# A change to a kernel

A Trainium2 kernel in raw Bass. Each change is traced through the code before it is run; then its result is given, and at the end why.

## The inputs

The reference program's inputs, by name, type and shape:

~~~text
L0_attn_x: float32 [8, 512, 128]
L0_attn_Wd_q_w: float32 [128, 64]
L0_attn_Wd_q_b: float32 [64]
L0_attn_Wu_q_w: float32 [64, 128]
L0_attn_Wu_q_b: float32 [128]
L0_attn_Wq_r_w: float32 [64, 128]
L0_attn_Wq_r_b: float32 [128]
L0_attn_Wk_r_w: float32 [128, 128]
L0_attn_Wk_r_b: float32 [128]
L0_attn_Wd_kv_w: float32 [128, 64]
L0_attn_Wd_kv_b: float32 [64]
L0_attn_Wu_k_w: float32 [64, 128]
L0_attn_Wu_k_b: float32 [128]
L0_attn_Wu_v_w: float32 [64, 128]
L0_attn_Wu_v_b: float32 [128]
L0_attn_Wo_w: float32 [128, 128]
L0_attn_Wo_b: float32 [128]
L0_ffn_W_r: float32 [128, 128]
L0_ffn_W_k: float32 [128, 128]
L0_ffn_W_v: float32 [128, 128]
L0_ffn_mu_r: float32 [128]
L0_ffn_mu_k: float32 [128]
~~~

## The kernel

This version passes the check below. Parts that the changes do not touch are left out, as marked.

~~~python
from contextlib import ExitStack
import concourse.bass as bass
from concourse import mybir
F32 = mybir.dt.float32
BF16 = mybir.dt.bfloat16
ACT = mybir.ActivationFunctionType
ALU = mybir.AluOpType
AX_X = mybir.AxisListType.X
P = 128
B, S, D = 8, 512, 128
H = 16
HD = D // H
DL = 64
T = S // P
UNITS = 4
HPU = H // UNITS
STEPS = 8
SPB = UNITS * STEPS
LEAD = 12
PAIRS = H // 2
GROUP = 64
RUNS = ((0, 3), (1, 2), (2, 1))
PRODUCTS = sum(n for _, n in RUNS)
ROWS = PRODUCTS * HD
ROWS_MAX = ROWS + 3
VW = 32
EPS = 1e-5
SCALE = 1.0 / float(H + DL + DL) ** 0.5
DMA = 16
DOWN, KROPE, KROPE_ROT, OUT, FFN_R, FFN_K, FFN_V, IDENT = range(8)
UP, QROPE, QROPE_ROT = range(3)
UP_V = 1
B_DOWN, B_UQ, B_QR, B_QR_ROT, B_UK, B_KR, B_KR_ROT, MU_R, MU_K, OMU_R, OMU_K = range(11)
STACKS = 2 * len(RUNS)
def head_of(u, j):
    return PAIRS * (j % 2) + 2 * u + j // 2
def build(nc, x, w_sq_dram, w_lat_dram, cols_dram, rows_dram, trig_dram, ident_dram, out):
    x_view = x.rearrange("b (t p) c -> b p t c", p=P)
    out_view = out.rearrange("b (t p) c -> b p t c", p=P)
    with ExitStack() as ctx:
        def sb(name, shape, dt=F32):
            return ctx.enter_context(nc.sbuf_tensor(name, shape, dt))
        def psum(name, shape, dt=F32):
            return ctx.enter_context(nc.psum_tensor(name, shape, dt))
        def sem(name):
            return ctx.enter_context(nc.semaphore(name))
        w_sq = sb("w_sq", [P, 8, P])
        w_lat = sb("w_lat", [P, 3, P])
# ... lines 49 to 55 left out
        mean_var = sb("mean_var", [P, T, 2])
        var_eps = sb("var_eps", [P, T])
        rstd = sb("rstd", [P, T])
        xn = sb("xn", [P, T, D])
        xT = sb("xT", [P, 1 + S])
        latT = sb("latT", [P, S])
        rot_c = {n: sb(f"{n}_rot_c", [P, S]) for n in "qk"}
        rot_s = {n: sb(f"{n}_rot_s", [P, S]) for n in "qk"}
        rot = {n: sb(f"{n}_rot", [P, S]) for n in "qk"}
        full = {n: sb(f"{n}_full", [P, S]) for n in "qk"}
        rest = {n: sb(f"{n}_rest", [P, S]) for n in "qk"}
        parts = {n: sb(f"{n}_parts", [P, 3, S], BF16) for n in "qk"}
        q_stack = [sb(f"q_stack{i}", [P, PAIRS, S], BF16) for i in range(2)]
        k_stack = [sb(f"k_stack{i}", [P, PAIRS, S], BF16) for i in range(2)]
        vals = [sb(f"vals{i}", [P, T, H, VW]) for i in range(2)]
        probs = sb("probs", [P, STEPS, 2, S])
        neg_max = [sb(f"neg_max{i}", [P, 2, 8]) for i in range(2)]
        max_rest = sb("max_rest", [P, 2, 8])
        max_cols = sb("max_cols", [P, P], BF16)
        max_parts = max_cols[:, 0:48].rearrange("p (g k c) -> p g k c", g=2, k=3)
        zeros = sb("zeros", [P, 2, 8])
        max_rows = [sb(f"max_rows{i}", [48, P], BF16) for i in range(2)]
        pv = [sb(f"pv{i}", [P, S]) for i in range(2)]
        num = sb("num", [P, S])
        den = sb("den", [P, S])
        rden = sb("rden", [P, S])
        attnT = sb("attnT", [P, S])
        mix_a = {n: sb(f"mix_a_{n}", [P, S]) for n in "rk"}
        mix_b = {n: sb(f"mix_b_{n}", [P, S]) for n in "rk"}
        mixed = {n: sb(f"mixed_{n}", [P, S]) for n in "rk"}
        gate = sb("gate", [P, T, D])
        relu = sb("relu", [P, S])
        relu_sq = sb("relu_sq", [P, S])
        gated = sb("gated", [P, T, D])
        x_bias = sb("x_bias", [P, T, D])
        base = [sb(f"base{i}", [P, T, D]) for i in range(2)]
        y = sb("y", [P, T, D])
        ps_max = [psum(f"ps_max{g}", [P, S]) for g in range(2)]
        ps_exp = [psum(f"ps_exp{i}", [P, 2, S]) for i in range(2)]
        ps_pv = psum("ps_pv", [P, S])
        ps_misc = psum("ps_misc", [P, S])
        ps_misc_bf = ps_misc[:, :].bitcast(BF16)
        ps_tok = ps_misc[:, :].rearrange("p (t c) -> p t c", t=T)
        spills = {n: nc.dram_tensor(f"{n}_spill", (3, HD, H, S), BF16, kind="Internal").ap() for n in "qk"}
        consts_in = sem("consts_in")
        fills = sem("fills")
        fills_dve = sem("fills_dve")
        omu_ready = sem("omu_ready")
        x_landed = sem("x_landed")
        stats_ready = sem("stats_ready")
        mv_ready = sem("mv_ready")
        var_ready = sem("var_ready")
        rstd_ready = sem("rstd_ready")
        xn_ready = sem("xn_ready")
        JOBS = ("xT", "k_cos", "k_sin", "lat", "k_lin", "q_cos", "q_sin", "q_lin", "vals",
                "ffn_r", "ffn_k", "ffn_v", "out", "max")
        ready = {n: sem(f"{n}_ready") for n in JOBS}
        taken = {n: sem(f"{n}_taken") for n in JOBS}
        rot_ready = {n: sem(f"{n}_rot_ready") for n in "qk"}
# ... lines 115 to 118 left out
        spilled = {n: sem(f"{n}_spilled") for n in "qk"}
        stacked = {n: sem(f"{n}_stacked") for n in "qk"}
        mix_half = sem("mix_half")
        mixed_ready = {n: sem(f"mixed_{n}_ready") for n in "rk"}
        relu_sq_ready = sem("relu_sq_ready")
        x_bias_ready = sem("x_bias_ready")
        base_ready = sem("base_ready")
        raw_scores = [sem(f"raw_scores{g}") for g in range(2)]
        row_max = [sem(f"row_max{g}") for g in range(2)]
        max_split = sem("max_split")
        max_parts_ready = sem("max_parts_ready")
        max_stacked = [sem(f"max_stacked{i}") for i in range(2)]
        scores_ready = sem("scores_ready")
        probs_ready = sem("probs_ready")
# ... lines 133 to 139 left out
        def batches(eng, body):
            body(0, 0)
            with eng.Fori(0, (B - 2) // 2) as i:
                body(2 * i + 1, 1)
                body(2 * i + 2, 0)
            body(B - 1, 1)
        def first(b):
            return isinstance(b, int) and b == 0
        def last(b):
            return isinstance(b, int) and b == B - 1
        @block.sync
        def _(sp):
            def value(count):
                if not isinstance(count, int):
                    sp.compute_val(count)
                return count
            def load_x(n, par):
                sp.dma_start(x_in[par][:, :, :], x_view[n]).then_inc(x_landed, DMA)
            def spill(name, n):
                copies_read = value(STACKS * DMA * n)
                sp.wait_ge(part2_ready[name], n + 1)
                if not (isinstance(n, int) and n == 0):
                    sp.wait_ge(stacked[name], copies_read)
                for part in range(3):
                    sp.dma_start(spills[name][part].rearrange("d h q -> h d q"),
                                 parts[name][:, part, :]).then_inc(spilled[name], DMA)
            def stack(name, n, par):
                scores_read = value(SPB * (n - 1))
                sp.wait_ge(spilled[name], 3 * DMA * (n + 1))
                if not (isinstance(n, int) and n < 2):
                    sp.wait_ge(scores_ready, scores_read)
                dst = (q_stack if name == "q" else k_stack)[par]
                for g in range(2):
                    at = GROUP * g
                    for q_part, count in RUNS:
                        heads = spills[name][:, :, PAIRS * g:PAIRS * (g + 1), :]
                        if name == "q":
                            src = heads[q_part:q_part + 1].to_broadcast([count, HD, PAIRS, S])
                        else:
                            src = heads[0:count]
                        sp.dma_start(dst[at:at + HD * count, :, :], src).then_inc(stacked[name], DMA)
                        at += HD * count
            def stack_max(unit, u, par, x_read=None):
                sp.wait_ge(taken["max"], unit + 1)
                if x_read is not None:
                    sp.wait_ge(x_bias_ready, x_read)
                for g in range(2):
                    at = GROUP * g + ROWS
                    sp.dma_start(q_stack[par][at:at + 3, 2 * u:2 * u + 2, :],
                                 max_rows[u % 2][24 * g:24 * g + 24, :]).then_inc(max_stacked[u % 2], DMA)
            def gather(unit, u, b):
                sp.wait_ge(pv_taken, unit + 1)
                if u == 0 and not first(b):
                    sp.wait_ge(attn_ready, b)
                for j in range(HPU):
                    at, r = HD * head_of(u, j), VW * j
                    sp.dma_start(num[at:at + HD, :], pv[u % 2][r:r + HD, :]).then_inc(pv_gathered[u % 2], DMA)
                    sp.dma_start(den[at:at + HD, :], pv[u % 2][r + HD:r + 2 * HD, :]).then_inc(pv_gathered[u % 2], DMA)
            def store(b):
                sp.wait_ge(taken["out"], b + 1)
                sp.dma_start(out_view[b], y[:, :, :]).then_inc(stored, DMA)
            def body(b, par):
                for s in range(SPB):
                    u = s // STEPS
                    if s == 0 and not last(b):
                        load_x(b + 1, 1 - par)
                    if s % STEPS == 3 and not (u == 0 and first(b)):
                        v = (u - 1) % UNITS
                        gather(UNITS * b + u - 1, v, b if u else b - 1)
                    if s % STEPS == 6:
                        nxt = u + 1
# ... lines 211 to 223 left out
                    if s == 17 and not first(b):
                        store(b - 1)
            sp.dma_start(x_in[0][:, :, :], x_view[0]).then_inc(x_landed, DMA)
            sp.dma_start(w_sq[:, :, :], w_sq_dram).then_inc(consts_in, DMA)
            sp.dma_start(cols[:, 0:9], cols_dram).then_inc(consts_in, DMA)
            sp.dma_start(trig[:, :, :], trig_dram).then_inc(consts_in, DMA)
            sp.dma_start(w_lat[:, :, :], w_lat_dram).then_inc(consts_in, DMA)
            sp.dma_start(rows[:, :, :], rows_dram).then_inc(consts_in, DMA)
            sp.dma_start(ident_bf[:, :], ident_dram).then_inc(consts_in, DMA)
            sp.wait_ge(fills, 3)
            for name in "kq":
                spill(name, 0)
# ... lines 236 to 239 left out
            store(B - 1)
            sp.wait_ge(stored, DMA * B)
        CONSTS = 6 * DMA
        @block.tensor
        def _(pe):
            mm = nc.tensor.matmul
            def project(job, w, rhs):
                mm(ps_misc[:, :], w, rhs, start=True, stop=True).then_inc(ready[job], 1)
            def transpose_x(n):
                pe.wait_ge(xn_ready, n + 1)
                if not (isinstance(n, int) and n == 0):
                    pe.wait_ge(taken["max"], UNITS * (n - 1) + 2)
                for t in range(T):
                    last_mm = nc.tensor.transpose(ps_tok[:, t, :], xn[:, t, :], w_sq[:, IDENT, :])
                last_mm.then_inc(ready["xT"], 1)
            def k_cos(n):
                pe.wait_ge(taken["xT"], n + 1)
                project("k_cos", w_sq[:, KROPE, :], xT[:, 1:1 + S])
            def k_sin(n):
                pe.wait_ge(taken["k_cos"], n + 1)
                project("k_sin", w_sq[:, KROPE_ROT, :], xT[:, 1:1 + S])
            def latents(n):
                pe.wait_ge(taken["k_sin"], n + 1)
                project("lat", w_sq[:, DOWN, :], xT[:, 1:1 + S])
            def k_lin(n):
                pe.wait_ge(taken["lat"], n + 1)
                project("k_lin", w_lat[DL:P, UP, :], latT[DL:P, :])
            def q_cos(n):
                pe.wait_ge(taken["k_lin"], n + 1)
                project("q_cos", w_lat[0:DL, QROPE, :], latT[0:DL, :])
            def q_sin(n):
                pe.wait_ge(taken["q_cos"], n + 1)
                project("q_sin", w_lat[0:DL, QROPE_ROT, :], latT[0:DL, :])
            def q_lin(n):
                pe.wait_ge(taken["q_sin"], n + 1)
                project("q_lin", w_lat[0:DL, UP, :], latT[0:DL, :])
            def values(n):
                pe.wait_ge(taken["q_lin"], n + 1)
                for t in range(T):
                    last_mm = mm(ps_tok[:, t, :], latT[DL:P, t * P:(t + 1) * P], w_lat[DL:P, UP_V, :],
                                 start=True, stop=True)
                last_mm.then_inc(ready["vals"], 1)
            def ffn_r(n, before):
                pe.wait_ge(*before)
                pe.wait_ge(mixed_ready["r"], n + 1)
                for t in range(T):
                    last_mm = mm(ps_tok[:, t, :], mixed["r"][:, t * P:(t + 1) * P], w_sq[:, FFN_R, :],
                                 start=True, stop=True)
                last_mm.then_inc(ready["ffn_r"], 1)
            def ffn_k(n):
                pe.wait_ge(taken["ffn_r"], n + 1)
                pe.wait_ge(mixed_ready["k"], n + 1)
                project("ffn_k", w_sq[:, FFN_K, :], mixed["k"][:, :])
            def ffn_v(n):
                pe.wait_ge(taken["ffn_k"], n + 1)
                pe.wait_ge(relu_sq_ready, n + 1)
                for t in range(T):
                    last_mm = mm(ps_tok[:, t, :], relu_sq[:, t * P:(t + 1) * P], w_sq[:, FFN_V, :],
                                 start=True, stop=True)
                last_mm.then_inc(ready["ffn_v"], 1)
            def transpose_max(unit, before):
                pe.wait_ge(*before)
                pe.wait_ge(max_parts_ready, unit + 1)
                nc.tensor.transpose(ps_misc_bf[:, 0:P], max_cols[:, :], ident_bf[:, :]).then_inc(ready["max"], 1)
            def out_projection(b, before):
                pe.wait_ge(*before)
                pe.wait_ge(attn_ready, b + 1)
                for t in range(T):
                    last_mm = mm(ps_tok[:, t, :], attnT[:, t * P:(t + 1) * P], w_sq[:, OUT, :],
                                 start=True, stop=True)
                last_mm.then_inc(ready["out"], 1)
            def scores_for_max(b, par, r, g):
                pair, qt = r // T, r % T
                if r == 0 and g == 0:
                    pe.wait_ge(stacked["k"], STACKS * DMA * (b + 1))
                    pe.wait_ge(stacked["q"], STACKS * DMA * (b + 1))
                if not (first(b) and r == 0):
                    pe.wait_ge(row_max[g], SPB * b + r)
                at = slice(GROUP * g, GROUP * g + ROWS)
                mm(ps_max[g][:, :], q_stack[par][at, pair, qt * P:(qt + 1) * P], k_stack[par][at, pair, :],
                   start=True, stop=True).then_inc(raw_scores[g], 1)
            def scores_for_exp(b, par, s):
                u, kt, pp = s // STEPS, s % STEPS // 2, s % 2
                pair = 2 * u + pp
                if s % STEPS == 0:
                    pe.wait_ge(max_stacked[u % 2], 2 * DMA * (UNITS // 2 * b + u // 2 + 1))
                if not (first(b) and s < 2):
                    pe.wait_ge(probs_ready, SPB * b + s - 1)
                for g in range(2):
                    at = slice(GROUP * g, GROUP * g + ROWS_MAX)
                    last_mm = mm(ps_exp[s % 2][:, g, :], k_stack[par][at, pair, kt * P:(kt + 1) * P],
                                 q_stack[par][at, pair, :], start=True, stop=True)
                last_mm.then_inc(scores_ready, 1)
            def probs_values(b, par, u, kt):
                pe.wait_ge(probs_ready, SPB * b + STEPS * u + 2 * kt + 2)
                if kt == 0 and not (first(b) and u == 0):
                    pe.wait_ge(pv_taken, UNITS * b + u)
                for j in range(HPU):
                    last_mm = mm(ps_pv[VW * j:VW * (j + 1), :], vals[par][:, kt, head_of(u, j), :],
                                 probs[:, 2 * kt + j // 2, j % 2, :], start=kt == 0, stop=kt == T - 1)
                last_mm.then_inc(pv_done, 1)
            def ahead(b, par, s, g):
                r = s + LEAD
                if r < SPB:
                    scores_for_max(b, par, r, g)
                elif not last(b):
                    scores_for_max(b + 1, 1 - par, r - SPB, g)
            def body(b, par):
                n, more = b + 1, not last(b)
                for s in range(SPB):
                    u = s // STEPS
# ... lines 351 to 359 left out
                    if s == 5:
                        transpose_max(UNITS * b + 1, (taken["max"], UNITS * b + 1))
                    if more:
                        if s == 5:
# ... lines 364 to 397 left out
            pe.wait_ge(consts_in, CONSTS)
            pe.wait_ge(fills, 3)
            transpose_x(0)
            k_cos(0)
# ... lines 402 to 419 left out
            probs_values(B - 1, 1, UNITS - 1, T - 1)
            out_projection(B - 1, (taken["max"], UNITS * B))
        @block.scalar
        def _(act):
            activation = nc.scalar.activation
            def take_xT(n):
                act.wait_ge(ready["xT"], n + 1)
                if not (isinstance(n, int) and n == 0):
                    act.wait_ge(ready["lat"], n)
                    act.wait_ge(mixed_ready["k"], n)
                activation(xT[:, 1:1 + S], ps_misc[:, :], ACT.Copy).then_inc(taken["xT"], 1)
            def take_latents(n):
                act.wait_ge(ready["lat"], n + 1)
                if not (isinstance(n, int) and n == 0):
                    act.wait_ge(ready["vals"], n)
                activation(latT[:, :], ps_misc[:, :], ACT.Identity,
                           bias=cols[:, B_DOWN:B_DOWN + 1]).then_inc(taken["lat"], 1)
            def part0(name, n):
                act.wait_ge(taken[f"{name}_lin"], n + 1)
                if not (isinstance(n, int) and n == 0):
                    act.wait_ge(stacked[name], STACKS * DMA * n)
                activation(parts[name][:, 0, :], full[name][:, :], ACT.Copy).then_inc(part0_ready[name], 1)
            def part1(name, n):
                act.wait_ge(rest_ready[name], n + 1)
                activation(parts[name][:, 1, :], rest[name][:, :], ACT.Copy).then_inc(part1_ready[name], 1)
            def take_max(b, u):
                act.wait_ge(ready["max"], UNITS * b + u + 1)
                if not (first(b) and u < 2):
                    act.wait_ge(max_stacked[u % 2], 2 * DMA * (UNITS // 2 * b + u // 2))
                activation(max_rows[u % 2][:, :], ps_misc_bf[0:48, 0:P], ACT.Copy).then_inc(taken["max"], 1)
            def take_ffn_r(n):
                act.wait_ge(ready["ffn_r"], n + 1)
                if not (isinstance(n, int) and n == 0):
                    act.wait_ge(taken["ffn_v"], n)
                activation(gate[:, :, :], ps_tok, ACT.Tanh, scale=0.5).then_inc(taken["ffn_r"], 1)
            def take_ffn_k(n):
                act.wait_ge(ready["ffn_k"], n + 1)
                if not (isinstance(n, int) and n == 0):
                    act.wait_ge(relu_sq_ready, n)
                activation(relu[:, :], ps_misc[:, :], ACT.Relu).then_inc(taken["ffn_k"], 1)
            def softmax_exp(b, s):
                act.wait_ge(scores_ready, SPB * b + s + 1)
                if not (first(b) and s < STEPS):
                    act.wait_ge(pv_done, T * (UNITS * b + s // STEPS - 1) + s % STEPS // 2 + 1)
                activation(probs[:, s % STEPS, :, :], ps_exp[s % 2][:, :, :], ACT.Exp,
                           scale=SCALE).then_inc(probs_ready, 1)
            def take_pv(b, u):
                act.wait_ge(pv_done, T * (UNITS * b + u + 1))
                if not (first(b) and u < 2):
                    act.wait_ge(pv_gathered[u % 2], 2 * HPU * DMA * (UNITS // 2 * b + u // 2))
                activation(pv[u % 2][:, :], ps_pv[:, :], ACT.Copy).then_inc(pv_taken, 1)
            def body(b, par):
                n, more = b + 1, not last(b)
                for s in range(SPB):
# ... lines 474 to 481 left out
                    if more:
# ... lines 483 to 496 left out
                        if s == 17:
                            take_ffn_k(n)
            act.wait_ge(consts_in, CONSTS)
            take_xT(0)
            take_latents(0)
# ... lines 502 to 511 left out
        def _(dve):
            vec = nc.vector
            def layer_norm_stats(n, par):
                dve.wait_ge(x_landed, DMA * (n + 1))
                for t in range(T):
                    last_op = vec.bn_stats(stats[:, t, :], x_in[par][:, t, :])
                last_op.then_inc(stats_ready, 1)
            def mean_variance(n):
                for t in range(T):
                    last_op = vec.bn_aggr(mean_var[:, t, :], stats[:, t, :])
                last_op.then_inc(mv_ready, 1)
                dve.wait_ge(mv_ready, n + 1)
                vec.tensor_scalar(var_eps[:, :], mean_var[:, :, 1], EPS, None, ALU.add).then_inc(var_ready, 1)
            def layer_norm(n, par):
                dve.wait_ge(rstd_ready, n + 1)
                if not (isinstance(n, int) and n == 0):
                    dve.wait_ge(ready["xT"], n)
                for t in range(T):
                    last_op = vec.tensor_scalar(xn[:, t, :], x_in[par][:, t, :], mean_var[:, t, 0:1],
                                                rstd[:, t:t + 1], ALU.subtract, ALU.mult)
                last_op.then_inc(xn_ready, 1)
            def rope_half(name, which, n):
                job = f"{name}_{which}"
                dve.wait_ge(ready[job], n + 1)
                if not (isinstance(n, int) and n == 0):
                    dve.wait_ge(rot_ready[name], n)
                bias = {"q_cos": B_QR, "q_sin": B_QR_ROT, "k_cos": B_KR, "k_sin": B_KR_ROT}[job]
                dst = (rot_c if which == "cos" else rot_s)[name]
                vec.scalar_tensor_tensor(dst[:, :], ps_misc[:, :], cols[:, bias:bias + 1],
                                         trig[:, 0 if which == "cos" else 1, :],
                                         ALU.add, ALU.mult).then_inc(taken[job], 1)
            def add_linear(name, n):
                dve.wait_ge(ready[f"{name}_lin"], n + 1)
                dve.wait_ge(rot_ready[name], n + 1)
                if not (isinstance(n, int) and n == 0):
                    dve.wait_ge(rest_ready[name], n)
                bias = B_UQ if name == "q" else B_UK
                vec.scalar_tensor_tensor(full[name][:, :], ps_misc[:, :], cols[:, bias:bias + 1],
                                         rot[name][:, :], ALU.add, ALU.add).then_inc(taken[f"{name}_lin"], 1)
            def take_values(n, par):
                dve.wait_ge(ready["vals"], n + 1)
                if not (isinstance(n, int) and n < 2):
                    dve.wait_ge(pv_done, T * UNITS * (n - 1))
                for t in range(T):
                    last_op = vec.tensor_tensor(vals[par][:, t, :, 0:HD],
                                                ps_tok[:, t, :].rearrange("p (h d) -> p h d", d=HD),
                                                rows[:, 0, :].rearrange("p (h d) -> p h d", d=HD), ALU.add)
                last_op.then_inc(taken["vals"], 1)
            def take_ffn_v(n):
                dve.wait_ge(ready["ffn_v"], n + 1)
                dve.wait_ge(taken["ffn_r"], n + 1)
                if not (isinstance(n, int) and n == 0):
                    dve.wait_ge(base_ready, n)
                vec.scalar_tensor_tensor(gated[:, :, :], gate[:, :, :], 1.0, ps_tok,
                                         ALU.add, ALU.mult).then_inc(taken["ffn_v"], 1)
            def normalise(b):
                for gathered in pv_gathered:
                    dve.wait_ge(gathered, HPU * DMA * UNITS * (b + 1))
                vec.reciprocal(rden[:, :], den[:, :]).then_inc(rden_ready, 1)
                dve.wait_ge(rden_ready, b + 1)
                if not first(b):
                    dve.wait_ge(ready["out"], b)
                vec.tensor_tensor(attnT[:, :], num[:, :], rden[:, :], ALU.mult).then_inc(attn_ready, 1)
            def finish(b, par):
                dve.wait_ge(ready["out"], b + 1)
                dve.wait_ge(base_ready, b + 1)
                if not first(b):
                    dve.wait_ge(stored, DMA * b)
                vec.tensor_tensor(y[:, :, :], ps_tok, base[par][:, :, :], ALU.add).then_inc(taken["out"], 1)
            def reduce_rows(b, r, g):
                unit, c = r // STEPS, r % STEPS
                dve.wait_ge(raw_scores[g], SPB * b + r + 1)
                if c == 0 and g == 0 and not (first(b) and unit < 2):
                    dve.wait_ge(max_parts_ready, UNITS * b + unit - 1)
                vec.tensor_reduce(neg_max[unit % 2][:, g, c:c + 1], ps_max[g][:, :], AX_X, ALU.max,
                                  negate=True).then_inc(row_max[g], 1)
            def ahead(b, s, g):
                r = s + LEAD
                if r < SPB:
                    reduce_rows(b, r, g)
                elif not last(b):
                    reduce_rows(b + 1, r - SPB, g)
            def body(b, par):
                n, more = b + 1, not last(b)
                for s in range(SPB):
                    ahead(b, s, 0)
                    if more and s == 3:
# ... lines 599 to 630 left out
            vec.memset(half[:, :], -0.5)
            vec.memset(xT[:, 0:1], 0.0).then_inc(fills, 1)
            dve.wait_ge(consts_in, CONSTS)
            vec.tensor_scalar(cols[:, OMU_R:OMU_K + 1], cols[:, MU_R:MU_K + 1], -1.0, 1.0,
                              ALU.mult, ALU.add).then_inc(omu_ready, 1)
            vec.tensor_scalar(w_sq[:, FFN_V, :], w_sq[:, FFN_V, :], 0.5, None, ALU.mult).then_inc(fills, 1)
            layer_norm_stats(0, 0)
            dve.wait_ge(stats_ready, 1)
# ... lines 639 to 655 left out
        def _(pool):
            gp = nc.gpsimd
            def inverse_std(n):
                pool.wait_ge(var_ready, n + 1)
                gp.tensor_tensor(rstd[:, :], var_eps[:, :], half[:, :], ALU.pow).then_inc(rstd_ready, 1)
            def add_halves(name, n):
                pool.wait_ge(taken[f"{name}_sin"], n + 1)
                if not (isinstance(n, int) and n == 0):
                    pool.wait_ge(taken[f"{name}_lin"], n)
                gp.tensor_tensor(rot[name][:, :], rot_c[name][:, :], rot_s[name][:, :],
                                 ALU.add).then_inc(rot_ready[name], 1)
            def rest_after_part0(name, n):
                pool.wait_ge(part0_ready[name], n + 1)
                gp.tensor_tensor(rest[name][:, :], full[name][:, :], parts[name][:, 0, :],
                                 ALU.subtract).then_inc(rest_ready[name], 1)
            def part2(name, n):
                pool.wait_ge(part1_ready[name], n + 1)
                gp.tensor_tensor(parts[name][:, 2, :], rest[name][:, :], parts[name][:, 1, :],
                                 ALU.subtract).then_inc(part2_ready[name], 1)
            def split_max(unit, u):
                for g in range(2):
                    pool.wait_ge(row_max[g], STEPS * (unit + 1))
                if not (isinstance(unit, int) and unit == 0):
                    pool.wait_ge(ready["max"], unit)
                src = neg_max[u % 2]
                gp.tensor_tensor(max_parts[:, :, 0, :], src[:, :, :], zeros[:, :, :],
                                 ALU.add).then_inc(max_split, 1)
                pool.wait_ge(max_split, 3 * unit + 1)
                gp.tensor_tensor(max_rest[:, :, :], src[:, :, :], max_parts[:, :, 0, :],
                                 ALU.subtract).then_inc(max_split, 1)
                pool.wait_ge(max_split, 3 * unit + 2)
                gp.tensor_tensor(max_parts[:, :, 1, :], max_rest[:, :, :], zeros[:, :, :],
                                 ALU.add).then_inc(max_split, 1)
                pool.wait_ge(max_split, 3 * unit + 3)
                gp.tensor_tensor(max_parts[:, :, 2, :], max_rest[:, :, :], max_parts[:, :, 1, :],
                                 ALU.subtract).then_inc(max_parts_ready, 1)
            def mix(name, n):
                mu, omu = (MU_R, OMU_R) if name == "r" else (MU_K, OMU_K)
                gp.tensor_scalar(mix_a[name][:, :], xT[:, 1:1 + S], cols[:, mu:mu + 1], None, ALU.mult)
                gp.tensor_scalar(mix_b[name][:, :], xT[:, 0:S], cols[:, omu:omu + 1], None,
                                 ALU.mult).then_inc(mix_half, 1)
                pool.wait_ge(mix_half, 2 * n + (1 if name == "r" else 2))
                if not (isinstance(n, int) and n == 0):
                    pool.wait_ge(ready[f"ffn_{name}"], n)
                gp.tensor_tensor(mixed[name][:, :], mix_a[name][:, :], mix_b[name][:, :],
                                 ALU.add).then_inc(mixed_ready[name], 1)
            def square(n):
                pool.wait_ge(taken["ffn_k"], n + 1)
                if not (isinstance(n, int) and n == 0):
                    pool.wait_ge(ready["ffn_v"], n)
                gp.tensor_tensor(relu_sq[:, :], relu[:, :], relu[:, :], ALU.mult).then_inc(relu_sq_ready, 1)
            def residual(n, par):
                for t in range(T):
                    last_op = gp.tensor_tensor(x_bias[:, t, :], x_in[par][:, t, :], rows[:, 1, :], ALU.add)
                last_op.then_inc(x_bias_ready, 1)
            def add_gated(n, par):
                pool.wait_ge(taken["ffn_v"], n + 1)
                pool.wait_ge(x_bias_ready, n + 1)
                if not (isinstance(n, int) and n < 2):
                    pool.wait_ge(taken["out"], n - 1)
                gp.tensor_tensor(base[par][:, :, :], x_bias[:, :, :], gated[:, :, :],
                                 ALU.add).then_inc(base_ready, 1)
            def body(b, par):
# ... lines 719 to 732 left out
                            add_halves("q", n)
                        if s == 13:
                            rest_after_part0("q", n)
                        if s == 14:
                            part2("q", n)
                            mix("r", n)
                            mix("k", n)
                        if s == 17:
                            square(n)
                            residual(n, 1 - par)
                        if s == 19:
                            add_gated(n, 1 - par)
            for buf in k_stack:
                gp.memset(buf[:, :, :], 1.0)
            gp.memset(max_cols[:, :], 0.0)
            gp.memset(zeros[:, :, :], 0.0).then_inc(fills, 1)
            pool.wait_ge(fills, 3)
            inverse_std(0)
            add_halves("k", 0)
            rest_after_part0("k", 0)
            part2("k", 0)
            add_halves("q", 0)
            rest_after_part0("q", 0)
            part2("q", 0)
            pool.wait_ge(omu_ready, 1)
            mix("r", 0)
            mix("k", 0)
            square(0)
            residual(0, 0)
            add_gated(0, 0)
            split_max(0, 0)
            batches(pool, body)
def kernel(**inputs):
    import numpy as np
    import ml_dtypes
    import concourse.bacc as bacc
    from concourse.bass_utils import run_bass_kernel_spmd
    g = {k[3:]: np.asarray(v) for k, v in inputs.items()}
    swap = np.arange(D).reshape(-1, 2)[:, ::-1].ravel()
    def w(name):
        return g[name]
    w_sq = np.stack([
        np.concatenate([w("attn_Wd_q_w"), w("attn_Wd_kv_w")], axis=1),
        w("attn_Wk_r_w"), w("attn_Wk_r_w")[:, swap], w("attn_Wo_w"),
        w("ffn_W_r").T, w("ffn_W_k").T, w("ffn_W_v").T, np.eye(D, dtype=np.float32),
    ], axis=1)
    w_lat = np.stack([
        np.concatenate([w("attn_Wu_q_w"), w("attn_Wu_k_w")], axis=0),
        np.concatenate([w("attn_Wq_r_w"), w("attn_Wu_v_w")], axis=0),
        np.concatenate([w("attn_Wq_r_w")[:, swap], np.zeros((DL, D), np.float32)], axis=0),
    ], axis=1)
    cols = np.stack([
        np.concatenate([w("attn_Wd_q_b"), w("attn_Wd_kv_b")]),
        w("attn_Wu_q_b"), w("attn_Wq_r_b"), w("attn_Wq_r_b")[swap],
        w("attn_Wu_k_b"), w("attn_Wk_r_b"), w("attn_Wk_r_b")[swap],
        w("ffn_mu_r"), w("ffn_mu_k"),
    ], axis=1)
    rows = np.stack([np.broadcast_to(w("attn_Wu_v_b"), (P, D)), np.broadcast_to(w("attn_Wo_b"), (P, D))], axis=1)
    theta = (np.float32(10000.0) ** (np.float32(-2.0) * np.arange(D // 2, dtype=np.float32))
             / np.float32(D // 2)).astype(np.float32)
    angle = (np.arange(S, dtype=np.float32)[None, :] * np.repeat(theta, 2)[:, None]).astype(np.float32)
    sign = np.where(np.arange(D) % 2 == 0, -1.0, 1.0).astype(np.float32)[:, None]
    trig = np.stack([np.cos(angle), np.sin(angle) * sign], axis=1).astype(np.float32)
    arrays = {
        "x_dram": g["attn_x"], "w_sq_dram": w_sq, "w_lat_dram": w_lat, "cols_dram": cols,
        "rows_dram": rows, "trig_dram": trig, "ident_dram": np.eye(P).astype(ml_dtypes.bfloat16),
    }
    arrays = {k: np.ascontiguousarray(v) for k, v in arrays.items()}
    nc = bacc.Bacc("TRN2", target_bir_lowering=False, num_devices=1)
    args = [nc.dram_tensor(k, v.shape, mybir.dt.from_np(v.dtype), kind="ExternalInput").ap()
            for k, v in arrays.items()]
    out = nc.dram_tensor("out_dram", (B, S, D), F32, kind="ExternalOutput").ap()
    build(nc, *args, out)
    r = run_bass_kernel_spmd(nc, [arrays], core_ids=[0])
    return r.results[0]["out_dram"]
~~~

## The check

Each version is built for the chip and then run in the instruction-level simulator with its race detector on. The run must end, and the outputs must be finite and agree with the reference within bounds. A version can fail by a data race, a semaphore race, a deadlock, NaN or inf, wrong values, a read of memory that it has not written, or a refusal by the build. The simulator fills memory that was never written with NaN and refuses most reads of bytes that still belong to an earlier tile. The race detector takes semaphore waits and drains, with what follows from them, as order. Queue order serves between TensorE's matmuls and transposes, except in the row-tile case below; on another engine it does not order a compute instruction's write after an earlier compute instruction's read, whatever the distance. It also counts as data races, when nothing orders them, two engines on one PSUM bank and 32-partition quadrant, reads included; two matmuls from different row tiles of one tiling mode into one bank and quadrant; and two Pool instructions in which different Q7 cores both read or both write the same 16 partitions, the cores being counted from each operand's start partition. A wait on an engine's compute instruction covers its earlier compute instructions. Most reads of SBUF or PSUM bytes last written under another tensor's name are refused, padding included.

## Change 1, to the kernel above

~~~diff
--- before.py
+++ after.py
@@ -1,5 +1,6 @@
 from contextlib import ExitStack
 import concourse.bass as bass
+import numpy as np
 from concourse import mybir
 F32 = mybir.dt.float32
 BF16 = mybir.dt.bfloat16
@@ -17,23 +18,22 @@
 STEPS = 8
 SPB = UNITS * STEPS
 LEAD = 12
-PAIRS = H // 2
-GROUP = 64
 RUNS = ((0, 3), (1, 2), (2, 1))
 PRODUCTS = sum(n for _, n in RUNS)
-ROWS = PRODUCTS * HD
-ROWS_MAX = ROWS + 3
+USED = PRODUCTS * HD
+ROWS = 96
+MAX_AT = ROWS
 VW = 32
 EPS = 1e-5
 SCALE = 1.0 / float(H + DL + DL) ** 0.5
+TWO_ONES = float(np.array([0x3F803F80], np.uint32).view(np.float32)[0])
 DMA = 16
 DOWN, KROPE, KROPE_ROT, OUT, FFN_R, FFN_K, FFN_V, IDENT = range(8)
 UP, QROPE, QROPE_ROT = range(3)
 UP_V = 1
 B_DOWN, B_UQ, B_QR, B_QR_ROT, B_UK, B_KR, B_KR_ROT, MU_R, MU_K, OMU_R, OMU_K = range(11)
-STACKS = 2 * len(RUNS)
-def head_of(u, j):
-    return PAIRS * (j % 2) + 2 * u + j // 2
+STACKS = len(RUNS)
+COLS_MAX = 3 * HPU * T
 def build(nc, x, w_sq_dram, w_lat_dram, cols_dram, rows_dram, trig_dram, ident_dram, out):
     x_view = x.rearrange("b (t p) c -> b p t c", p=P)
     out_view = out.rearrange("b (t p) c -> b p t c", p=P)
@@ -65,16 +65,16 @@
         full = {n: sb(f"{n}_full", [P, S]) for n in "qk"}
         rest = {n: sb(f"{n}_rest", [P, S]) for n in "qk"}
         parts = {n: sb(f"{n}_parts", [P, 3, S], BF16) for n in "qk"}
-        q_stack = [sb(f"q_stack{i}", [P, PAIRS, S], BF16) for i in range(2)]
-        k_stack = [sb(f"k_stack{i}", [P, PAIRS, S], BF16) for i in range(2)]
+        q_stack = [sb(f"q_stack{i}", [P, H, S], BF16) for i in range(2)]
+        k_stack = [sb(f"k_stack{i}", [P, H, S], BF16) for i in range(2)]
         vals = [sb(f"vals{i}", [P, T, H, VW]) for i in range(2)]
         probs = sb("probs", [P, STEPS, 2, S])
-        neg_max = [sb(f"neg_max{i}", [P, 2, 8]) for i in range(2)]
-        max_rest = sb("max_rest", [P, 2, 8])
+        neg_max = [sb(f"neg_max{i}", [P, HPU * T]) for i in range(2)]
+        max_rest = sb("max_rest", [P, HPU * T])
         max_cols = sb("max_cols", [P, P], BF16)
-        max_parts = max_cols[:, 0:48].rearrange("p (g k c) -> p g k c", g=2, k=3)
-        zeros = sb("zeros", [P, 2, 8])
-        max_rows = [sb(f"max_rows{i}", [48, P], BF16) for i in range(2)]
+        max_parts = max_cols[:, 0:COLS_MAX].rearrange("p (k c) -> p k c", k=3)
+        zeros = sb("zeros", [P, HPU * T])
+        max_rows = [sb(f"max_rows{i}", [COLS_MAX, P], BF16) for i in range(2)]
         pv = [sb(f"pv{i}", [P, S]) for i in range(2)]
         num = sb("num", [P, S])
         den = sb("den", [P, S])
@@ -99,7 +99,7 @@
         spills = {n: nc.dram_tensor(f"{n}_spill", (3, HD, H, S), BF16, kind="Internal").ap() for n in "qk"}
         consts_in = sem("consts_in")
         fills = sem("fills")
-        fills_dve = sem("fills_dve")
+        cleared = sem("cleared")
         omu_ready = sem("omu_ready")
         x_landed = sem("x_landed")
         stats_ready = sem("stats_ready")
@@ -169,30 +169,26 @@
                 if not (isinstance(n, int) and n < 2):
                     sp.wait_ge(scores_ready, scores_read)
                 dst = (q_stack if name == "q" else k_stack)[par]
-                for g in range(2):
-                    at = GROUP * g
-                    for q_part, count in RUNS:
-                        heads = spills[name][:, :, PAIRS * g:PAIRS * (g + 1), :]
-                        if name == "q":
-                            src = heads[q_part:q_part + 1].to_broadcast([count, HD, PAIRS, S])
-                        else:
-                            src = heads[0:count]
-                        sp.dma_start(dst[at:at + HD * count, :, :], src).then_inc(stacked[name], DMA)
-                        at += HD * count
+                at = 0
+                for q_part, count in RUNS:
+                    if name == "q":
+                        src = spills[name][q_part:q_part + 1].to_broadcast([count, HD, H, S])
+                    else:
+                        src = spills[name][0:count]
+                    sp.dma_start(dst[at:at + HD * count, :, :], src).then_inc(stacked[name], DMA)
+                    at += HD * count
             def stack_max(unit, u, par, x_read=None):
                 sp.wait_ge(taken["max"], unit + 1)
                 if x_read is not None:
                     sp.wait_ge(x_bias_ready, x_read)
-                for g in range(2):
-                    at = GROUP * g + ROWS
-                    sp.dma_start(q_stack[par][at:at + 3, 2 * u:2 * u + 2, :],
-                                 max_rows[u % 2][24 * g:24 * g + 24, :]).then_inc(max_stacked[u % 2], DMA)
+                sp.dma_start(q_stack[par][MAX_AT:MAX_AT + 3, HPU * u:HPU * (u + 1), :],
+                             max_rows[u % 2][:, :]).then_inc(max_stacked[u % 2], DMA)
             def gather(unit, u, b):
                 sp.wait_ge(pv_taken, unit + 1)
                 if u == 0 and not first(b):
                     sp.wait_ge(attn_ready, b)
                 for j in range(HPU):
-                    at, r = HD * head_of(u, j), VW * j
+                    at, r = HD * (HPU * u + j), VW * j
                     sp.dma_start(num[at:at + HD, :], pv[u % 2][r:r + HD, :]).then_inc(pv_gathered[u % 2], DMA)
                     sp.dma_start(den[at:at + HD, :], pv[u % 2][r + HD:r + 2 * HD, :]).then_inc(pv_gathered[u % 2], DMA)
             def store(b):
@@ -309,33 +305,31 @@
                                  start=True, stop=True)
                 last_mm.then_inc(ready["out"], 1)
             def scores_for_max(b, par, r, g):
-                pair, qt = r // T, r % T
+                head, qt = 2 * (r // T) + g, r % T
                 if r == 0 and g == 0:
                     pe.wait_ge(stacked["k"], STACKS * DMA * (b + 1))
                     pe.wait_ge(stacked["q"], STACKS * DMA * (b + 1))
                 if not (first(b) and r == 0):
                     pe.wait_ge(row_max[g], SPB * b + r)
-                at = slice(GROUP * g, GROUP * g + ROWS)
-                mm(ps_max[g][:, :], q_stack[par][at, pair, qt * P:(qt + 1) * P], k_stack[par][at, pair, :],
-                   start=True, stop=True).then_inc(raw_scores[g], 1)
+                mm(ps_max[g][:, :], q_stack[par][0:ROWS, head, qt * P:(qt + 1) * P],
+                   k_stack[par][0:ROWS, head, :], start=True, stop=True).then_inc(raw_scores[g], 1)
             def scores_for_exp(b, par, s):
                 u, kt, pp = s // STEPS, s % STEPS // 2, s % 2
-                pair = 2 * u + pp
                 if s % STEPS == 0:
-                    pe.wait_ge(max_stacked[u % 2], 2 * DMA * (UNITS // 2 * b + u // 2 + 1))
+                    pe.wait_ge(max_stacked[u % 2], DMA * (UNITS // 2 * b + u // 2 + 1))
                 if not (first(b) and s < 2):
                     pe.wait_ge(probs_ready, SPB * b + s - 1)
                 for g in range(2):
-                    at = slice(GROUP * g, GROUP * g + ROWS_MAX)
-                    last_mm = mm(ps_exp[s % 2][:, g, :], k_stack[par][at, pair, kt * P:(kt + 1) * P],
-                                 q_stack[par][at, pair, :], start=True, stop=True)
+                    head = HPU * u + 2 * pp + g
+                    last_mm = mm(ps_exp[s % 2][:, g, :], k_stack[par][:, head, kt * P:(kt + 1) * P],
+                                 q_stack[par][:, head, :], start=True, stop=True)
                 last_mm.then_inc(scores_ready, 1)
             def probs_values(b, par, u, kt):
                 pe.wait_ge(probs_ready, SPB * b + STEPS * u + 2 * kt + 2)
                 if kt == 0 and not (first(b) and u == 0):
                     pe.wait_ge(pv_taken, UNITS * b + u)
                 for j in range(HPU):
-                    last_mm = mm(ps_pv[VW * j:VW * (j + 1), :], vals[par][:, kt, head_of(u, j), :],
+                    last_mm = mm(ps_pv[VW * j:VW * (j + 1), :], vals[par][:, kt, HPU * u + j, :],
                                  probs[:, 2 * kt + j // 2, j % 2, :], start=kt == 0, stop=kt == T - 1)
                 last_mm.then_inc(pv_done, 1)
             def ahead(b, par, s, g):
@@ -445,8 +439,8 @@
             def take_max(b, u):
                 act.wait_ge(ready["max"], UNITS * b + u + 1)
                 if not (first(b) and u < 2):
-                    act.wait_ge(max_stacked[u % 2], 2 * DMA * (UNITS // 2 * b + u // 2))
-                activation(max_rows[u % 2][:, :], ps_misc_bf[0:48, 0:P], ACT.Copy).then_inc(taken["max"], 1)
+                    act.wait_ge(max_stacked[u % 2], DMA * (UNITS // 2 * b + u // 2))
+                activation(max_rows[u % 2][:, :], ps_misc_bf[0:COLS_MAX, 0:P], ACT.Copy).then_inc(taken["max"], 1)
             def take_ffn_r(n):
                 act.wait_ge(ready["ffn_r"], n + 1)
                 if not (isinstance(n, int) and n == 0):
@@ -583,7 +577,8 @@
                 dve.wait_ge(raw_scores[g], SPB * b + r + 1)
                 if c == 0 and g == 0 and not (first(b) and unit < 2):
                     dve.wait_ge(max_parts_ready, UNITS * b + unit - 1)
-                vec.tensor_reduce(neg_max[unit % 2][:, g, c:c + 1], ps_max[g][:, :], AX_X, ALU.max,
+                col = T * (2 * (c // T) + g) + c % T
+                vec.tensor_reduce(neg_max[unit % 2][:, col:col + 1], ps_max[g][:, :], AX_X, ALU.max,
                                   negate=True).then_inc(row_max[g], 1)
             def ahead(b, s, g):
                 r = s + LEAD
@@ -678,16 +673,16 @@
                 if not (isinstance(unit, int) and unit == 0):
                     pool.wait_ge(ready["max"], unit)
                 src = neg_max[u % 2]
-                gp.tensor_tensor(max_parts[:, :, 0, :], src[:, :, :], zeros[:, :, :],
+                gp.tensor_tensor(max_parts[:, 0, :], src[:, :], zeros[:, :],
                                  ALU.add).then_inc(max_split, 1)
                 pool.wait_ge(max_split, 3 * unit + 1)
-                gp.tensor_tensor(max_rest[:, :, :], src[:, :, :], max_parts[:, :, 0, :],
+                gp.tensor_tensor(max_rest[:, :], src[:, :], max_parts[:, 0, :],
                                  ALU.subtract).then_inc(max_split, 1)
                 pool.wait_ge(max_split, 3 * unit + 2)
-                gp.tensor_tensor(max_parts[:, :, 1, :], max_rest[:, :, :], zeros[:, :, :],
+                gp.tensor_tensor(max_parts[:, 1, :], max_rest[:, :], zeros[:, :],
                                  ALU.add).then_inc(max_split, 1)
                 pool.wait_ge(max_split, 3 * unit + 3)
-                gp.tensor_tensor(max_parts[:, :, 2, :], max_rest[:, :, :], max_parts[:, :, 1, :],
+                gp.tensor_tensor(max_parts[:, 2, :], max_rest[:, :], max_parts[:, 1, :],
                                  ALU.subtract).then_inc(max_parts_ready, 1)
             def mix(name, n):
                 mu, omu = (MU_R, OMU_R) if name == "r" else (MU_K, OMU_K)
@@ -742,10 +737,15 @@
                             residual(n, 1 - par)
                         if s == 19:
                             add_gated(n, 1 - par)
-            for buf in k_stack:
-                gp.memset(buf[:, :, :], 1.0)
+            def clear_stacks(par):
+                gp.memset(q_stack[par][:, :, :].bitcast(F32), 0.0)
+                gp.memset(k_stack[par][:, :, :].bitcast(F32), 0.0).then_inc(cleared, 1)
+                pool.wait_ge(cleared, 2 * par + 1)
+                gp.memset(k_stack[par][MAX_AT:P, :, :].bitcast(F32), TWO_ONES).then_inc(cleared, 1)
+                pool.wait_ge(cleared, 2 * par + 2)
+            clear_stacks(0)
             gp.memset(max_cols[:, :], 0.0)
-            gp.memset(zeros[:, :, :], 0.0).then_inc(fills, 1)
+            gp.memset(zeros[:, :], 0.0).then_inc(fills, 1)
             pool.wait_ge(fills, 3)
             inverse_std(0)
             add_halves("k", 0)
@@ -761,9 +761,9 @@
             residual(0, 0)
             add_gated(0, 0)
             split_max(0, 0)
+            clear_stacks(1)
             batches(pool, body)
 def kernel(**inputs):
-    import numpy as np
     import ml_dtypes
     import concourse.bacc as bacc
     from concourse.bass_utils import run_bass_kernel_spmd
~~~

### Trace

1. The hunks in order:
   - Constants: `GROUP`, `PAIRS`, `ROWS_MAX` and `head_of` go. `ROWS` becomes 96, `MAX_AT` 96, `STACKS` 3, `COLS_MAX` 48, and `TWO_ONES` is new.
   - Buffers: both stacks become `[P, H, S]`. `neg_max`, `max_rest` and `zeros` become `[P, 16]`. `max_parts` becomes `(k, c)`.
   - Semaphores: `fills_dve` is replaced by `cleared`.
   - SP: `stack` issues three DMAs per name, `stack_max` one per unit, and `gather` uses head `4u+j`.
   - PE: max matmuls use partitions 0:96, exp matmuls all 128, with new head indices. `max_stacked` targets are halved.
   - ACT: `take_max` target is halved. DVE: the reduce writes column `col`. Pool: `split_max` shapes change, and `clear_stacks` is new.
   - Host: the numpy import moves to the top.

2. Space: the stacks grow from 32 to 64 KiB per partition. The printed buffers come to about 195,100 bytes:
   - weights 5,632; mean/var/rstd/xn/xT/latT 6,212; rope and rest buffers 20,480; parts 6,144
   - stacks 65,536; vals 16,384; probs 32,768; max buffers 1,024
   - pv/num/den/rden/attnT 12,288; mixes 12,288; the rest of the FFN and output 16,384

   The left-out declarations hold `x_in`, `trig`, `rows`, `cols`, `ident_bf`, `stats` and `half`. From their uses they need about 9,600 bytes, giving roughly 204,800. The Trainium skill's SBUF page gives about 208 KiB usable, or 212,992. Some 8 KiB remain, though part of the sum is inferred. PSUM is unchanged at 2+4+1+1 = 8 banks.

3. Does every row of the stacks have a writer?
   - `RUNS` writes 24, 16 and 8 partitions, at 0:24, 24:40 and 40:48. They are disjoint.
   - Rows 48:96 are zero in both stacks.
   - Rows 96:128 of k come from `TWO_ONES`. Its word 0x3F803F80 is two bf16 halves 0x3F80, each 1.0.
   - Rows 96:99 of q receive the maxima, and 99:128 stay zero.

   The exp matmul therefore adds the three max parts times 1, and 29 terms of 0 times 1. The max matmul adds 48 zero products. No NaN and no extra term appears.

4. Is the memset itself legal and ordered? `[P,16,512]` bf16 viewed as F32 is `[P,16,256]`, and its start is 4-byte aligned. The second k memset starts at partition 96, so core 0 writes partitions that core 6 wrote in the first. `pool.wait_ge(cleared, 2 * par + 1)` stands between. With par 0 the increments reach 1 and 2. With par 1 they reach 3 and 4, with targets 3 and 4. The q memset before the k one is covered by the same wait. The second wait keeps the following full-partition Pool instruction apart from the offset memset. Both directions are closed.

5. Does `clear_stacks(1)` race with batch 1's loads? It comes after `split_max(0, 0)` and before `batches(pool, body)`. `stack(name, 1, 1)` waits `spilled[name]` at 96. Those spills waited `part2_ready[name]` at 2, which Pool gives in its batch-0 body, after its wait for `cleared` 4. So both memsets finish before any DMA into slot 1, for q and for k. Max rows for slot 1 begin at unit 4, through `taken["max"]` 5 and `max_parts_ready` 5, also later on Pool. PE reads slot 1 only after `stacked` 96 for both names. The chain closes this. For slot 0 the same chain starts at `part2_ready` 1, after `clear_stacks(0)`.

6. Is reuse of a slot safe? For n = 2, `stack` waits `scores_ready` at 32, which is all exp matmuls of batch 0. Their max matmuls precede them, since those exp scores depend on the maxima. For n = 7 the target is 192, batches 0 to 5. The max DMA for a later batch comes from scores that need that batch's stacks, so it follows this wait. During a batch, max matmuls read 0:96 while the max DMA writes 96:99. Exp matmuls read rows 96:99 only of their own unit's heads, after `max_stacked`. An earlier unit's exp read touches other heads. No unordered overlap is found.

7. `stacked` counts: one batch gives 3 × 16 = 48 per name. PE's target at b = 0 is 48 and at b = 7 is 384, the full total. `spill` and `part0` use `STACKS * DMA * n`, which means all copies of batch n-1 have read. The broadcast source `[count, 8, 16, 512]` matches `[8*count, 16, 512]` in order.

8. `max_stacked` counts: each parity gets one increment of 16 per unit, two units per batch. At b = 0, u = 0 or 1, PE waits 16; for u = 2 or 3 it waits 32. At b = 7, u = 3 it waits 256, the total. `take_max` waits 16 at b = 0, u = 2, the DMA that read the same `max_rows` slot. A next DMA on that parity is issued only after `taken["max"]`, and that copy follows the previous count. No two DMAs in flight share the count.

9. Are heads consistent?
   - Max step r uses head `2*(r//4)+g`. In unit 1, r = 8 to 11 gives heads 4 and 5, and r = 12 to 15 gives 6 and 7.
   - `col` at c = 5, g = 1 is 4*(2+1)+1 = 13: local head 3, query tile 1. At c = 7, g = 1 it is 15.
   - The transpose puts part k at rows 16k + 4j + qt. Flattened, 48 × 128 fits `[3, 4, 512]` in order k, j, qt, query. The source keeps its partitions in dim 0.
   - Exp at pp, g uses head 4u+2pp+g, stored in `probs[:, 2kt+pp, g]`. `probs_values` reads j//2, j%2 for head 4u+j, the same head. `gather` places it at 8*(4u+j), and the spill used partition 8h+d.

   The permutation closes.

10. `split_max` and `neg_max`: both `row_max` semaphores are awaited at 8*(unit+1) before the read. Columns 0:16 are then all written. The three split steps keep their waits 3*unit+1 to +3. `max_cols[:, 48:128]` keeps its memset, so the 128-wide transpose reads written data. The operands are all `[P, 16]`.

11. Row tiles: the two former groups at partitions 0 and 64 are gone. The K = 96 and K = 128 matmuls start at partition 0 and write full 512-column banks, `ps_max[g]` or `ps_exp[..][:, g]`. Each of those banks receives only one kind of matmul. `start=True, stop=True` overwrites each time. Reuse waits on `row_max[g]` and `probs_ready` are unchanged.

12. Removed name: no printed line other than its declaration uses `fills_dve`. The left-out DVE lines cannot be checked. `fills` still collects three increments, and its waits are 3. `head_of`, `PAIRS` and `GROUP` have no remaining printed use. `np` is available to `kernel` through the module import.

13. No fault was found. The riskiest new access is Pool's late memset of stack slot 1 against the DMAs of batch 1. It is closed by `pool.wait_ge(cleared, 2 * par + 2)` ahead of `part2` for n = 1, and by `sp.wait_ge(spilled[name], 3 * DMA * (n + 1))`. The remaining doubt lies in unseen lines and in the inferred part of the space sum. The forecast is a pass.

Verdict before the run: it passes the check (chance of passing: 88 in 100).

### Result

The version passed the check.

## Why change 1 passed

A near version failed with a data race:

~~~text
RaceCondition: Serialization hazard (Pool instruction with Q7 core 6 writing SBUF partitions 96-111 then Pool instruction with Q7 core 0 writing SBUF partitions 96-111): the earlier instruction is Pool instruction #8 and engine Pool is only synchronized with Pool instructions through #4 when the current instruction issues; two Q7 cores both reading, or both writing, the same 16 SBUF partitions at the same time can corrupt data and hang the Pool engine (seen on trn2 hardware). Make the Pool engine wait for the earlier instruction's completion before it issues the current one.
Earlier instruction:
[cut]
~~~

From that version to this one:

~~~diff
--- before.py
+++ after.py
@@ -1,4 +1,5 @@
 from contextlib import ExitStack
 import concourse.bass as bass
+import numpy as np
 from concourse import mybir
 F32 = mybir.dt.float32
@@ -26,4 +27,5 @@
 EPS = 1e-5
 SCALE = 1.0 / float(H + DL + DL) ** 0.5
+TWO_ONES = float(np.array([0x3F803F80], np.uint32).view(np.float32)[0])
 DMA = 16
 DOWN, KROPE, KROPE_ROT, OUT, FFN_R, FFN_K, FFN_V, IDENT = range(8)
@@ -98,5 +100,5 @@
         consts_in = sem("consts_in")
         fills = sem("fills")
-        fills_dve = sem("fills_dve")
+        cleared = sem("cleared")
         omu_ready = sem("omu_ready")
         x_landed = sem("x_landed")
@@ -736,8 +738,11 @@
                         if s == 19:
                             add_gated(n, 1 - par)
-            for buf in q_stack + k_stack:
-                gp.memset(buf[:, :, :], 0.0)
-            for buf in k_stack:
-                gp.memset(buf[MAX_AT:P, :, :], 1.0)
+            def clear_stacks(par):
+                gp.memset(q_stack[par][:, :, :].bitcast(F32), 0.0)
+                gp.memset(k_stack[par][:, :, :].bitcast(F32), 0.0).then_inc(cleared, 1)
+                pool.wait_ge(cleared, 2 * par + 1)
+                gp.memset(k_stack[par][MAX_AT:P, :, :].bitcast(F32), TWO_ONES).then_inc(cleared, 1)
+                pool.wait_ge(cleared, 2 * par + 2)
+            clear_stacks(0)
             gp.memset(max_cols[:, :], 0.0)
             gp.memset(zeros[:, :], 0.0).then_inc(fills, 1)
@@ -757,7 +762,7 @@
             add_gated(0, 0)
             split_max(0, 0)
+            clear_stacks(1)
             batches(pool, body)
 def kernel(**inputs):
-    import numpy as np
     import ml_dtypes
     import concourse.bacc as bacc
~~~

The easiest place to break was the ones fill of `k_stack[par][MAX_AT:P, :, :]`. Cores are counted from the operand's start partition, so in this memset core 0 writes partitions 96-111. In the full-height memsets before it, core 6 writes them. Pool's queue order does not hold one core back for another.

`pool.wait_ge(cleared, 2 * par + 1)` follows the increment on the full `k_stack` memset, so both zero fills are complete first. `pool.wait_ge(cleared, 2 * par + 2)` then separates the offset fill from the next full-height Pool instruction.

The near version issued four full memsets and then `gp.memset(buf[MAX_AT:P, :, :], 1.0)` with no wait between them. Its message names core 6 writing 96-111, then core 0 writing 96-111. The likely pair is the last full memset and the first offset one. The pair need not share a buffer, because the message's rule speaks of the same 16 partitions. The kernel before the change filled `k_stack` only at full height, so no core changed partitions there.

The deciding rule comes from the check's text and the message. The GPSIMD page supports it: consecutive Pool instructions are no barrier between cores. Removing only one of the two waits was not run.

On a chip. No chip run of this version is shown, and a pass in the simulator leaves that open.

The trace in hindsight. The forecast was right. Step 4 decided it: it found core 0 on partitions core 6 had written and checked the targets 1 and 2, then 3 and 4, against the increments. Step 2 recounts to 195,140 printed bytes and, with inferred buffers, about 204,800. It rested on left-out declarations, and the pass settles that everything fits. Step 12 left `fills_dve` open in unseen lines, and the pass settles that too. Step 5 relied on the `part2` calls in Pool's body, of which only the one for q is printed. Step 13 ranked the late fill of slot 1 against the DMAs as riskiest, while the near version's run shows the core hazard of step 4.

To carry over. When a change adds a Pool memset that starts at a partition other than 0 near full-height Pool instructions, recount the cores from each operand's start and look for a completion wait on both sides, even when the buffers differ.
